# A change to a kernel

A Trainium2 kernel in Tile for eight cores. Each change is traced through the code before it is run; then its result is given, and at the end why.

## The inputs

From the reference program:

~~~python
kernel_name = 'mk_macaron_d1_jaxref_r4_2dcbd9'
~~~

The reference program's inputs, by name, type and shape, before any split over the cores:

~~~text
L0_attn_x: bfloat16 [8, 512, 512]
L0_attn_Wq: bfloat16 [512, 1024]
L0_attn_Wk: bfloat16 [512, 256]
L0_attn_Wv: bfloat16 [512, 128]
L0_attn_Wo: bfloat16 [512, 512]
L0_attn_lq1: bfloat16 [16, 32]
L0_attn_lq2: bfloat16 [16, 32]
L0_attn_lk1: bfloat16 [16, 32]
L0_attn_lk2: bfloat16 [16, 32]
L0_attn_rms_w: bfloat16 [32]
L0_ffn_router_w: bfloat16 [512, 16]
L0_ffn_router_b: bfloat16 [16]
L0_ffn_expert_w: bfloat16 [512, 512]
L0_ffn_expert_b: bfloat16 [512]
~~~

## The kernel

This version passes the check below. Parts that the changes do not touch are left out, as marked.

~~~python
import contextlib
import numpy as np
import ml_dtypes
import concourse.tile as tile
import concourse.bass as bass
from concourse import mybir
from concourse.libnrt import PhysicalAddress, get_dma_mask_from_physical, logical_to_physical_core_id
F32 = mybir.dt.float32
F16 = mybir.dt.float16
BF16 = mybir.dt.bfloat16
I32 = mybir.dt.int32
ALU = mybir.AluOpType
ACTF = mybir.ActivationFunctionType
AX = mybir.AxisListType
B, S, E, H, KVH, D = 8, 512, 512, 16, 4, 32
NE = 16
LAM_INIT = 0.8 - 0.6 * float(np.exp(-0.3 * 0))
NEG = -1e30
RG = [list(range(8))]
def input_shard_spec():
    return {"L0_attn_x": (("core_a", "core_b", "hbm"), None, None)}
def _consts():
# ... lines 23 to 68 left out
def kernel(tc, ins, outs):
# ... lines 70 to 80 left out
    with contextlib.ExitStack() as es:
        P1 = es.enter_context(tc.sbuf_pool(name="persist", bufs=1))
        W = es.enter_context(tc.sbuf_pool(name="work", bufs=2))
        W4 = es.enter_context(tc.sbuf_pool(name="work4", bufs=4))
        PE_ = es.enter_context(tc.psum_pool(name="pse", bufs=4))
        PD = es.enter_context(tc.psum_pool(name="psd", bufs=2))
        PM = es.enter_context(tc.psum_pool(name="psm", bufs=1))
        x_sb = P1.tile([128, 4, 512], BF16, name="x_sb")
        cb = P1.tile([128, cb_np.shape[1]], BF16, name="cb")
# ... lines 90 to 92 left out
        rw = P1.tile([128, 4, 16], BF16, name="rw")
        nc.scalar.dma_start(out=rw[:], in_=ins["L0_ffn_router_w"].rearrange("(c p) n -> p c n", p=128))
        rb = P1.tile([1, 16], BF16, name="rb")
        nc.scalar.dma_start(out=rb[:], in_=ins["L0_ffn_router_b"].rearrange("(o n) -> o n", o=1))
        warm = P1.tile([1, 2], F32, name="warm")
# ... lines 98 to 100 left out
        cf = P1.tile([128, cf_np.shape[1]], F32, name="cf")
        nc.sync.dma_start(out=cf[:], in_=cf_d[:])
        Wq = P1.tile([128, 4, 1024], BF16, name="Wq")
        for h in range(2):
            nc.sync.dma_start(out=Wq[:, :, 512 * h:512 * h + 512], in_=ins["L0_attn_Wq"][:, 512 * h:512 * h + 512].rearrange("(c p) n -> p c n", p=128))
        Wkv = P1.tile([128, 4, 400], BF16, name="Wkv")
# ... lines 107 to 109 left out
        rope = P1.tile([128, 4, 2, 64], F16, name="rope")
        nc.sync.dma_start(out=rope[:], in_=rope_d[:].rearrange("p (t s n) -> p t s n", t=4, s=2))
        We_t = P1.tile([128, 2048], BF16, name="We", tag="We")
        We = We_t[:, 0:2048].rearrange("p (c n) -> p c n", c=4)
        nc.sync.dma_start(out=We, in_=ins["L0_ffn_expert_w"].rearrange("(c p) n -> p c n", p=128))
        be = P1.tile([1, 512], BF16, name="be")
        nc.sync.dma_start(out=be[:], in_=ins["L0_ffn_expert_b"].rearrange("(o n) -> o n", o=1))
        cs = P1.tile([16, 388], F32, name="cs")
        nc.sync.dma_start(out=cs[:], in_=cs_d[:])
        ci = P1.tile([128, 8], I32, name="ci")
        nc.sync.dma_start(out=ci[:], in_=ci_d[:])
        c16 = P1.tile([128, 144], F16, name="c16")
        nc.sync.dma_start(out=c16[:], in_=c16_d[:])
        nc.sync.dma_start(out=cb[:, 256:], in_=cb_d[:, 256:])
        lq = P1.tile([16, 4, 32], BF16, name="lq")
        for i, nm in enumerate(["lq1", "lk1", "lq2", "lk2"]):
            nc.sync.dma_start(out=lq[:, i, :], in_=ins["L0_attn_" + nm][:, :])
        Wo = P1.tile([128, 4, 512], BF16, name="Wo")
        rmsw = P1.tile([128, 1], BF16, name="rmsw")
# ... lines 129 to 137 left out
        onecol = cf[:, 306:307]
# ... lines 139 to 149 left out
        def weight_prep():
            csr_ps = PM.tile([128, 16], F32, name="csr_ps", tag="mm")
            for c in range(4):
                nc.tensor.matmul(csr_ps[:], ones, rw[:, c, :], start=(c == 0), stop=(c == 3))
            rb_ps = PM.tile([128, 16], F32, name="rb_ps", tag="mm")
            nc.tensor.matmul(rb_ps[:], ones[0:1, :], rb[:], start=True, stop=True)
            csr = P1.tile([128, 16], F32, name="csr")
            nc.vector.tensor_scalar(out=csr[:], in0=csr_ps[:], scalar1=-1.0, scalar2=None, op0=ALU.mult)
            rbb = P1.tile([128, 16], F32, name="rbb")
            nc.vector.tensor_copy(rbb[:], rb_ps[:])
            state["csr"], state["rbb"] = csr, rbb
        def attn_prep():
            vt = P1.tile([128, 4, 4, 33], BF16, name="vt")
            nc.gpsimd.memset(vt[:], 1.0)
            kz = P1.tile([128, 4, 2, 512], F16, name="kz")
            nc.gpsimd.memset(kz[:], 0.0)
            state.update(kz=kz, vt=vt)
        def lambda_steps():
            rmsws = P1.tile([128, 1], F32, name="rmsws")
            nc.gpsimd.tensor_scalar(out=rmsws[:], in0=rmsw[:], scalar1=float(1.0 - LAM_INIT), scalar2=None, op0=ALU.mult)
            lp = W.tile([16, 2, 32], F32, name="lp")
# ... lines 171 to 173 left out
            ls = W.tile([16, 2], F32, name="ls")
            nc.vector.tensor_reduce(out=ls[:], in_=lp[:], axis=AX.X, op=ALU.add)
            le = W.tile([16, 2], F32, name="le")
            nc.scalar.activation(le[:], ls[:], ACTF.Exp)
            yield
            lamh = W.tile([16, 1], F32, name="lamh")
            nc.vector.scalar_tensor_tensor(out=lamh[:], in0=le[:, 0:1], scalar=LAM_INIT, in1=le[:, 1:2], op0=ALU.add, op1=ALU.subtract)
            lamr = W.tile([16, 4], F32, name="lamr")
            nc.vector.tensor_scalar(out=lamr[:], in0=lamoh[0:16, :], scalar1=lamh[:], scalar2=None, op0=ALU.mult)
            yield
            lam_ps = PD.tile([128, 4], F32, name="lam_ps", tag="dT")
            nc.tensor.matmul(lam_ps[:], lamsel[0:16, :], lamr[:], start=True, stop=True)
            lam = P1.tile([128, 4], F32, name="lam")
            nc.vector.tensor_copy(lam[:], lam_ps[:])
            lamc = P1.tile([128, 4, 2], F32, name="lamc")
# ... lines 189 to 191 left out
        def stats(tag):
            st = P1.tile([128, 4, 6], F32, name="st" + tag)
            state["st" + tag] = st
            mv = P1.tile([128, 4, 2], F32, name="mv" + tag)
            ve = P1.tile([128, 4], F32, name="ve" + tag)
            rstd = P1.tile([128, 4], F32, name="rstd" + tag)
            def f(t, src):
                nc.vector.bn_stats(st[:, t, :], src)
                nc.vector.bn_aggr(mv[:, t, :], st[:, t, :])
                nc.gpsimd.tensor_scalar(out=ve[:, t:t + 1], in0=mv[:, t, 1:2], scalar1=1e-5, scalar2=None, op0=ALU.add)
                nc.gpsimd.tensor_tensor(out=rstd[:, t:t + 1], in0=ve[:, t:t + 1], in1=mhalf[:, 0:1], op=ALU.pow)
            return f, mv, rstd
        def transpose_tile(sb, dst, t, eng):
            tp = PM.tile([128, 4, 128], BF16, name="tp", tag="mm")
            for c in range(4):
                nc.tensor.transpose(tp[:, c, :], sb[:, c * 128:(c + 1) * 128], ident)
            if eng is nc.scalar:
                eng.copy(dst[:, :, t * 128:(t + 1) * 128], tp[:])
            else:
                eng.tensor_copy(dst[:, :, t * 128:(t + 1) * 128], tp[:])
        class FFN:
            def __init__(self, tag):
                self.tag = tag
                self.sf, self.mv, self.rstd = stats(tag)
                self.st = state["st" + tag]
                self.Sx = P1.tile([128, 4, 16], F32, name="Sx" + tag)
                self.ST = P1.tile([16, 512], F32, name="ST" + tag, tag="ST")
            def pre_steps(self, t, l0):
                l1 = W.tile([128, 16], F32, name="l1")
                nc.vector.scalar_tensor_tensor(out=l1[:], in0=state["csr"][:], scalar=self.mv[:, t, 0:1], in1=l0, op0=ALU.mult, op1=ALU.add)
                yield
                l2 = W.tile([128, 16], F32, name="l2")
                nc.vector.scalar_tensor_tensor(out=l2[:], in0=l1[:], scalar=self.rstd[:, t:t + 1], in1=state["rbb"][:], op0=ALU.mult, op1=ALU.add)
                mx = W.tile([128, 1], F32, name="lmx")
                nc.vector.tensor_reduce(out=mx[:], in_=l2[:], axis=AX.X, op=ALU.max, negate=True)
                ex = W.tile([128, 16], F32, name="lexp")
                sm = W.tile([128, 1], F32, name="lsm")
                nc.scalar.activation(ex[:], l2[:], ACTF.Exp, bias=mx[:], scale=1.0, accum_out=sm[:])
                yield
                rs = W.tile([128, 1], F32, name="lrs")
                nc.vector.reciprocal(rs[:], sm[:])
                nc.vector.tensor_scalar(out=self.Sx[:, t, :], in0=ex[:], scalar1=rs[:], scalar2=None, op0=ALU.mult)
                stp = atb[0:16, 384:512]
                nc.tensor.transpose(stp, self.Sx[:, t, :], identf)
                yield
                nc.vector.tensor_copy(self.ST[:, t * 128:(t + 1) * 128], stp)
            def normed(self, t):
                nc.gpsimd.tensor_scalar(out=self.xn[:, t, :], in0=self.x[:, t, :], scalar1=self.mv[:, t, 0:1], scalar2=self.rstd[:, t:t + 1], op0=ALU.subtract, op1=ALU.mult)
            def turned(self, t):
                tr(self.xn[:, t, :], self.xT, t)
            def expert(self, t):
                u = PE_.tile([128, 512], F32, name="u", tag="en")
                for c in range(4):
                    nc.tensor.matmul(u[:], self.xT[:, c, t * 128:(t + 1) * 128], We[:, c, :], start=(c == 0), stop=False)
                nc.tensor.matmul(u[:], ones[0:1, :], be[:], start=False, stop=True)
                nc.scalar.mul(self.y[:, t, :], u[:], 0.5)
            def exchange(self):
                self.recv = P1.tile([16, 512], F32, name="recv" + self.tag, tag="recv")
                with tc.collective(replica_groups=RG, shared_outs=[self.recv[:]], sems=1) as cc:
                    (sem,) = cc.sems
                    inc = cc.remote_dma_broadcast_einops(self.recv[:], self.ST[:], remote_sem=sem, rearrange="R (S e) t -> S (R e) t")
                    cc.wait_inc(sem, inc, acquire=[self.recv[:]])
            def select(self, fill=lambda where: None):
                tag, recv = self.tag, self.recv
                vps = [PE_.tile([128, 512], F32, name="vps%d" % i, tag="en")[:] for i in range(2)]
                for r2 in range(2):
                    nc.tensor.matmul(vps[r2], selr[0:16, r2 * 128:(r2 + 1) * 128], recv[:], start=True, stop=True)
                vals_t = P1.tile([128, 1024], F32, name="vals" + tag, tag="vals")
# ... lines 260 to 263 left out
                NR = 6
                lo_i = P1.tile([128, NR + 1], I32, name="lo_i" + tag)
                thr_i = P1.tile([128, NR], I32, name="thr_i" + tag)
                bs_i = P1.tile([128, NR], I32, name="bs_i" + tag)
                nc.vector.memset(lo_i[:, 0:1], 0)
                for r in range(NR):
                    s = 26 - 4 * r
                    th = ci[:, 0:1] if r == 0 else thr_i[:, r:r + 1]
                    junk = P1.tile([128, 1024], BF16, name="junk", tag="dgx")
                    cnt = W.tile([128, 1], F16, name="cnt")
                    nc.vector.tensor_scalar(out=junk[:], in0=vals, scalar1=th.bitcast(F32), scalar2=0.0,
                                            op0=ALU.is_ge, op1=ALU.add, accum_out=cnt[:])
                    tot = PM.tile([128, 16], F32, name="tot", tag="mm")
# ... lines 277 to 282 left out
                    j2 = W.tile([128, 16], F32, name="j2")
                    idx = W.tile([128, 1], F32, name="idx")
# ... lines 285 to 292 left out
                tsel = W.tile([128, 2], F32, name="tsel")
                nc.vector.tensor_scalar(out=tsel[:], in0=ohe, scalar1=lo_i[:, NR:NR + 1].bitcast(F32), scalar2=None, op0=ALU.mult)
                tps = PM.tile([128, 2], F32, name="tps", tag="mm")
                nc.tensor.matmul(tps[:], pick, tsel[:], start=True, stop=True)
                tmine = P1.tile([128, 2], F32, name="tmine" + tag)
                nc.vector.tensor_copy(tmine[:], tps[:])
                tall = P1.tile([128, 8, 2], F32, name="tall" + tag)
# ... lines 300 to 304 left out
                ge = W.tile([128, 4, 16], F32, name="ge")
# ... lines 306 to 308 left out
                self.w = P1.tile([128, 4], F32, name="w" + tag)
                nc.vector.tensor_reduce(out=self.w[:], in_=ge[:], axis=AX.X, op=ALU.add)
        ET = mybir.EngineType
# ... lines 312 to 315 left out
        xrT = P1.tile([128, 4, 512], BF16, name="xrT", tag="xrT")
        lg = PM.tile([128, 4, 16], F32, name="lg1", tag="at")
        vxe = P1.tile([128, 4], F32, name="vxe")
        stdx = P1.tile([128, 4], F32, name="stdx")
        seq = [0, 1, 2, 3]
        for t in seq:
            nc.vector.bn_stats(st[:, t, :], x_sb[:, t, :])
            nc.vector.bn_aggr(mv[:, t, :], st[:, t, :])
            tp = PE_.tile([128, 4, 128], BF16, name="tpx", tag="en")
# ... lines 325 to 334 left out
        def keep_warm(n):
            wps = PD.tile([128, 512], F32, name="wps", tag="dT")
            for i in range(n):
                nc.tensor.matmul(wps[:], ident, x_sb[:, i % 4, :], start=True, stop=True)
        keep_warm(7)
        def b16(ap):
            return ap.unsqueeze(2).broadcast_to([128, 4, 16])
        xn = P1.tile([128, 4, 512], BF16, name="xn1", tag="x1a")
        def norm(eng, t):
            eng.tensor_scalar(out=xn[:, t, :], in0=x_sb[:, t, :], scalar1=mv[:, t, 0:1], scalar2=rstd[:, t:t + 1], op0=ALU.subtract, op1=ALU.mult)
        l1 = W.tile([128, 4, 16], F32, name="l1a")
# ... lines 346 to 349 left out
        mx = W.tile([128, 4], F32, name="mx4")
# ... lines 351 to 353 left out
        lgr = P1.tile([128, 4, 16], F32, name="lgr")
        nc.scalar.copy(lgr[:], lg[:])
        norm(nc.vector, 0)
        sm = W.tile([128, 4], F32, name="sm4")
        nc.vector.tensor_reduce(out=sm[:], in_=f1.Sx[:], axis=AX.X, op=ALU.add)
        nc.vector.reciprocal(sm[:], sm[:])
        nc.vector.tensor_tensor(out=f1.Sx[:], in0=f1.Sx[:], in1=b16(sm[:]), op=ALU.mult)
        stp = PM.tile([16, 4, 128], F32, name="stp1", tag="mm")
# ... lines 362 to 367 left out
        xnT = P1.tile([128, 4, 512], BF16, name="xnT", tag="xnT")
        ycT = P1.tile([128, 4, 512], BF16, name="ycT", tag="xrT")
        AB = P1.tile([128, 2, 4, 1408], F16, name="AB", tag="AB")
        y1 = P1.tile([128, 4, 512], F32, name="y1", tag="y")
        cov = P1.tile([128, 4], F32, name="cov")
        yr = P1.tile([128, 4, 16], F32, name="yr")
        sy = P1.tile([128, 2, 4], F32, name="sy")
        my = P1.tile([128, 4], F32, name="my")
        def tr(src, dst, t):
            tp = PD.tile([128, 4, 128], BF16, name="tpf", tag="dT")
            for c in range(4):
                nc.tensor.transpose(tp[:, c, :], src[:, c * 128:(c + 1) * 128], ident)
            nc.scalar.copy(dst[:, :, t * 128:(t + 1) * 128], tp[:])
        for t in range(1, 4):
            norm(nc.vector, t)
        for t in range(4):
            tr(xn[:, t, :], xnT, t)
        keep_warm(3)
        nc.gpsimd.tensor_tensor(out=stdx[:], in0=vxe[:], in1=rstd[:], op=ALU.mult)
        attn_prep()
        Rs, Ts, ycs = {}, {}, {}
        def proj(part, t, ci):
            T = ycT if part else xnT
            if ci == 0:
                Rs[part, t] = W.tile([128, 20, 64], F16, name="R", bufs=3)
            R = Rs[part, t]
            ps = PE_.tile([128, 512], F32, name="pj", tag="en")
            wn = 400 if ci == 2 else 512
            for c in range(4):
                wt = Wkv[:, c, 0:wn] if ci == 2 else Wq[:, c, 512 * ci:512 * ci + 512]
                nc.tensor.matmul(ps[:, 0:wn], T[:, c, t * 128:(t + 1) * 128], wt, start=(c == 0), stop=(c == 3))
            if ci < 2:
                nc.scalar.copy(R[:, 8 * ci:8 * ci + 8, :].rearrange("p h (a w i) -> p (h a) w i", a=2, w=2),
                               ps[:].rearrange("p (m i w) -> p m w i", i=16, w=2))
            else:
                nc.scalar.mul(R[:, 16:20, :].rearrange("p h (a w i) -> p (h a) w i", a=2, w=2),
                              ps[:, 0:256].rearrange("p (m i w) -> p m w i", i=16, w=2), float(1.0 / np.sqrt(D)))
                nc.scalar.copy(AB[:, part, t, 1280:1408], ps[:, 256:384])
                if part:
                    nc.scalar.copy(yr[:, t, :], ps[:, 384:400])
        def half(ap, w):
            return ap.rearrange("p h (a w i) -> p h a w i", a=2, w=2)[:, :, :, w, :]
        def q4(ap, a):
            return ap[:, 0:16, :].rearrange("p (g h) (a e) -> p a g h e", g=4, a=2)[:, a]
        def k4(ap):
            return ap[:, 16:20, :].rearrange("p g (a e) -> p g a e", a=2)
        def rope1(part, t):
            T1 = W.tile([128, 20, 64], F16, name="T1", bufs=3)
            T2 = W.tile([128, 20, 64], F16, name="T2", bufs=3)
            Ts[part, t] = T1, T2
            nc.vector.tensor_tensor(out=T1[:], in0=Rs[part, t][:], in1=rope[:, t, 0, :].unsqueeze(1).broadcast_to([128, 20, 64]), op=ALU.mult)
        def rope2(part, t):
            R = Rs.pop((part, t))
            T1, T2 = Ts.pop((part, t))
            sin = rope[:, t, 1, :].rearrange("p (a w i) -> p a w i", a=2, w=2)
            for w in range(2):
                nc.vector.tensor_tensor(out=half(T2[:], w), in0=half(R[:], 1 - w), in1=sin[:, :, w, :].unsqueeze(1).broadcast_to([128, 20, 2, 16]), op=ALU.mult)
            eng = nc.vector if (part, t) == (1, 3) else nc.gpsimd
            for a in range(2):
                eng.tensor_tensor(out=AB[:, part, t, 0:1024].rearrange("p (a h g e) -> p a g h e", a=2, h=4, g=4)[:, a], in0=q4(T1[:], a), in1=q4(T2[:], a), op=ALU.add)
            eng.tensor_tensor(out=AB[:, part, t, 1024:1280].rearrange("p (a g e) -> p g a e", a=2, g=4), in0=k4(T1[:]), in1=k4(T2[:]), op=ALU.add)
        def expert1(t):
            u = PD.tile([128, 512], F32, name="u1", tag="dT")
            for c in range(4):
                nc.tensor.matmul(u[:], xnT[:, c, t * 128:(t + 1) * 128], We[:, c, :], start=(c == 0), stop=False)
            nc.tensor.matmul(u[:], ones[0:1, :], be[:], start=False, stop=True)
            nc.scalar.activation(y1[:, t, :], u[:], ACTF.Copy, scale=0.5, accum_out=sy[:, 0, t:t + 1])
            sqj = W.tile([128, 512], BF16, name="sqj")
            nc.scalar.activation(sqj[:], u[:], ACTF.Square, scale=0.5, accum_out=sy[:, 1, t:t + 1])
        def centre(t):
            nc.vector.tensor_scalar(out=my[:, t:t + 1], in0=sy[:, 0, t:t + 1], scalar1=1.0 / 512, scalar2=None, op0=ALU.mult)
            ycs[t] = W.tile([128, 512], BF16, name="yc", bufs=4)
            nc.vector.tensor_scalar(out=ycs[t][:], in0=y1[:, t, :], scalar1=my[:, t:t + 1], scalar2=None, op0=ALU.subtract)
        def covar(t):
            cvj = W.tile([128, 512], BF16, name="cvj", tag="sqj")
            nc.vector.tensor_tensor_reduce(out=cvj[:], in0=xn[:, t, :], in1=ycs[t][:], scale=1.0, scalar=0.0, op0=ALU.mult, op1=ALU.add, accum_out=cov[:, t:t + 1])
        eeb = P1.tile([128, 16384], BF16, name="eeb", tag="big")
        ees = P1.tile([128, 8192], BF16, name="ees")
        order = [15, 7, 6, 14, 5, 4, 13, 3, 12, 2, 11, 1, 10, 0, 9, 8]
        def ee_view(j):
            if j >= 8:
                o = ((15 - j) % 4) * 4096
                return eeb[:, o:o + 4096].rearrange("p (g a n) -> p g a n", g=4, a=2)
            o = ((7 - j) % 4) * 2048
            return ees[:, o:o + 2048].rearrange("p (g a n) -> p g a n", g=4, a=2)
        def pad_init(j):
            n = 32 * (j + 1)
            nc.gpsimd.memset(ee_view(j)[:, :, :, n:128 * ((n + 127) // 128)], 0.0)
        peq, dvq, done = [], [], set()
        def P(name, need, f, *a):
            peq.append((name, need, f, a))
        def V(name, need, f, *a):
            dvq.append((name, need, f, a))
        def pA(t):
            for i in range(3):
                P("A%d%d" % (t, i), None, proj, 0, t, i)
        def pC(t):
            P("c%d" % t, "yc%d" % t, lambda: tr(ycs[t][:], ycT, t))
        def pB(t):
            for i in range(3):
                P("B%d%d" % (t, i), None, proj, 1, t, i)
        def pU(t):
            P("U%d" % t, None, expert1, t)
        def vR(p, t):
            V("R%d%d" % (p, t), "AB"[p] + "%d2" % t, rope1, p, t)
            V("S%d%d" % (p, t), None, rope2, p, t)
        def vA(t):
            vR(0, t)
        def vB(t):
            vR(1, t)
        def vY(t):
            V("yc%d" % t, "U%d" % t, centre, t)
        def vC(t):
            V("cv%d" % t, "U%d" % t, covar, t)
# ... lines 482 to 485 left out
        def run_v():
            name, need, f, a = dvq[0]
            if need and need not in done:
                return False
            dvq.pop(0)
            f(*a)
            done.add(name)
            return True
        def run_p():
            name, need, f, a = peq[0]
            while need and need not in done:
                if not run_v():
                    raise RuntimeError(name)
            peq.pop(0)
            f(*a)
            done.add(name)
        def lagged(k):
            if not dvq:
                return False
            need = dvq[0][1]
            if need and (need not in done or need in recent[-k:]):
                return False
            return run_v()
        recent = []
        def beat(npe, ndv, lag=1):
            for _ in range(npe):
                if peq:
                    recent.append(peq[0][0])
                    run_p()
                    if peq and peq[0][0][0] == "c" and peq[0][1] in done:
                        run_p()
            for _ in range(ndv):
                lagged(lag)
        def fill(where):
            if where == "wait":
                while peq:
                    beat(1, 1)
                while dvq:
                    run_v()
                keep_warm(8)
            elif where == "vps":
                beat(3, 1, 1)
            else:
                next(lams, None)
                beat(2, 2, 2)
                pad_init((14, 6, 13, 5, 12, 4)[where])
        while peq[0][0] != "A20":
            beat(1, 1)
        lams = lambda_steps()
        next(lams)
        f1.select(fill)
        vy = P1.tile([128, 4], F32, name="vy")
        nc.gpsimd.tensor_tensor(out=vy[:], in0=my[:], in1=my[:], op=ALU.mult)
        sqm = P1.tile([128, 4], F32, name="sqm")
# ... lines 540 to 543 left out
        al = P1.tile([128, 3, 4], F32, name="al")
# ... lines 545 to 551 left out
        qT = P1.tile([128, 2, 16, 4, 32], F16, name="qT")
        kz, vt, lam = state["kz"], state["vt"], state["lam"]
        dgx = P1.tile([128, 4, 2, 128], F16, name="dgx", tag="dgx")
# ... lines 555 to 557 left out
        def combine_k(t):
            ps = PE_.tile([128, 2, 128], F32, name="ck", tag="en")
            for a in range(2):
                for i in range(2):
                    nc.tensor.matmul(ps[:, a, :], AB[:, i, t, 1024 + 128 * a:1152 + 128 * a], dgx[:, t, i, :], start=(i == 0), stop=(i == 1))
            for g in range(4):
                pg = slice(32 * g, 32 * g + 32)
                dst = kz[pg, g, :, 128 * t:128 * t + 128]
                if t % 2:
                    nc.vector.tensor_copy(dst, ps[pg, :, :])
                else:
                    nc.scalar.copy(dst, ps[pg, :, :])
        def combine_q(t, a, pool, tag):
            ps = pool.tile([128, 4, 128], F32, name="cq", tag=tag)
            for h in range(4):
                o = 512 * a + 128 * h
                for i in range(2):
                    nc.tensor.matmul(ps[:, h, :], AB[:, i, t, o:o + 128], dgx[:, t, i, :], start=(i == 0), stop=(i == 1))
            dst = qT[:, a, 4 * t:4 * t + 4, :, :]
            src = ps[:].rearrange("p h (j q) -> p j h q", q=32)
            if a:
                nc.scalar.copy(dst, src)
            else:
                nc.vector.tensor_copy(dst, src)
        def combine_v():
            ps = PD.tile([128, 4, 128], F32, name="cv", tag="dT")
            for t in range(4):
                for i in range(2):
                    nc.tensor.matmul(ps[:, t, :], dgx[:, t, i, :], AB[:, i, t, 1280:1408], start=(i == 0), stop=(i == 1))
            nc.scalar.copy(vt[:, :, :, 0:32], ps[:].rearrange("p t (g d) -> p t g d", g=4))
# ... lines 588 to 591 left out
        def combine_rest():
            for t in (1, None, 2, 0):
                if t is None:
                    combine_v()
                    yield
                else:
                    for a in range(2):
                        combine_q(t, a, PD, "dT")
                        yield
        x1 = y1
        nbase = P1.tile([128, 4, 16], F32, name="nbase")
        WoT = P1.tile([128, 4, 4, 128], BF16, name="WoT", tag="xrT")
        Wor = P1.tile([128, 4, 16], BF16, name="Wor")
        def router_side():
            nb = W.tile([128, 4, 16], F32, name="nb")
            for t in range(4):
                nc.vector.scalar_tensor_tensor(out=nb[:, t, :], in0=csr[:], scalar=my[:, t:t + 1], in1=yr[:, t, :], op0=ALU.mult, op1=ALU.subtract)
            for t in range(4):
                nc.vector.scalar_tensor_tensor(out=nbase[:, t, :], in0=nb[:, t, :], scalar=f1.w[:, t:t + 1], in1=lgr[:, t, :], op0=ALU.mult, op1=ALU.subtract)
            yield
            for h in range(4):
                tp = PM.tile([128, 4, 128], BF16, name="tpw", tag="mm")
                for c in range(4):
                    nc.tensor.transpose(tp[:, c, :], Wo[:, h, 128 * c:128 * c + 128], ident)
                yield
                nc.vector.tensor_copy(WoT[:, h], tp[:])
                yield
            wps = PM.tile([128, 4, 16], F32, name="wor_ps", tag="mm")
            for h in range(4):
                for c in range(4):
                    nc.tensor.matmul(wps[:, h, :], WoT[:, h, c, :], rw[:, c, :], start=(c == 0), stop=(c == 3))
            yield
            nc.vector.tensor_copy(Wor[:], wps[:])
        def residual():
            for t in range(4):
                nc.gpsimd.tensor_scalar(out=x1[:, t, :], in0=y1[:, t, :], scalar1=f1.w[:, t:t + 1], scalar2=None, op0=ALU.mult)
                yield
                nc.gpsimd.tensor_tensor(out=x1[:, t, :], in0=x1[:, t, :], in1=x_sb[:, t, :], op=ALU.add)
                yield
        x2 = P1.tile([128, 4, 512], F32, name="x2", tag="Wq")
        Z2all = P1.tile([128, 16, 4], F32, name="Z2all")
        Zall = P1.tile([128, 16, 4, 2], F32, name="Zall")
        lamc = state["lamc"]
        f2 = FFN("f2")
        J = {}
        ans = P1.tile([128, 4, 4, 4, 32], BF16, name="ans", tag="xnT")
        atb = PM.tile([128, 512], F32, name="atb", tag="at")
        slots = [0]
        def att_view():
            slots[0] ^= 1
            o = 132 * slots[0]
            return atb[:, o:o + 132].rearrange("p (g d) -> p g d", g=4)
        def units(j):
            k = 4 if j < 4 else 2 if j < 8 else 1
            return [list(range(g, g + k)) for g in range(0, 4, k)]
        def s1a(j, gs):
            n = 32 * (j + 1)
            k = len(gs)
            if gs[0] == 0:
                J[j] = dict(nmx=W4.tile([128, 4, 2], F32, name="nmxf", bufs=8), ee=ee_view(j))
            d = J[j]
            d["en%d" % gs[0]] = en = []
            for a in range(2):
                e = PE_.tile([128, k, 512 // k], F32, name="en", tag="en")
# ... lines 656 to 659 left out
        def s1max(j, gs):
            d = J[j]
            n = 32 * (j + 1)
            g0, k = gs[0], len(gs)
            for a, m in ((0, min(n, 64)), (1, n)):
                nc.vector.tensor_reduce(out=d["nmx"][:, g0:g0 + k, a], in_=d["en%d" % g0][a][:, :, 0:m], axis=AX.X, op=ALU.max, negate=True)
                yield
        def s1b(j, gs):
            d = J[j]
            n = 32 * (j + 1)
            en = d["en%d" % gs[0]]
            for a in range(2):
                for i, g in enumerate(gs):
                    nc.scalar.activation(d["ee"][:, g, a, 0:n], en[a][:, i, 0:n], ACTF.Exp, bias=d["nmx"][:, g, a:a + 1], scale=1.0, accum_out=Zall[:, j, g, a:a + 1])
        def small(j):
            d = J[j]
            ee = d["ee"]
            d["rz"] = rz = W4.tile([128, 4, 2], F32, name="rzf", bufs=8)
# ... lines 678 to 680 left out
            es = W.tile([128, 4, 2, 32], F32, name="es")
            nc.gpsimd.tensor_tensor(out=es[:], in0=ee[:, :, :, 0:32], in1=rz[:].unsqueeze(3).broadcast_to([128, 4, 2, 32]), op=ALU.mult)
            ds = W.tile([128, 4, 32], F32, name="ds", bufs=3)
# ... lines 684 to 686 left out
            d["dg"] = dg = W4.tile([128, 4, 128], BF16, name="dg")
# ... lines 688 to 690 left out
            d["nM"] = nM = W4.tile([128, 4], F32, name="nMf", bufs=8)
# ... lines 692 to 696 left out
        def prep_t(j, gs):
            d = J[j]
            n = 32 * (j + 1)
            npad = 128 * ((n + 127) // 128)
            k = len(gs)
            d["t%d" % gs[0]] = t_ = W4.tile([128, k, 512 // k], BF16, name="t_")
            wait_s2.append((j, gs))
            for i, g in enumerate(gs):
                nc.vector.tensor_scalar(out=t_[:, i, 0:npad], in0=d["ee"][:, g, 1, 0:npad], scalar1=d["rz"][:, g, 1:2], scalar2=d["nM"][:, g:g + 1], op0=ALU.mult, op1=ALU.add)
                yield
        def s2(j, gs):
            d = J[j]
            nch = (j + 4) // 4
            k = len(gs)
            ee, dg, t_ = d["ee"], d["dg"], d["t%d" % gs[0]]
            d["dT"] = dT = PD.tile([128, k, 4 // k, 128], F32, name="dT", tag="dT")
            for i, g in enumerate(gs):
                for ch in range(nch):
                    last = ch == nch - 1
                    cs = slice(128 * ch, 128 * ch + 128)
                    nc.tensor.matmul(dT[:, i, ch, :], ee[:, g, 0, cs], dg[:, g, :], start=True, stop=False)
                    nc.tensor.matmul(dT[:, i, ch, :], t_[:, i, cs], ident, start=False, stop=not last)
                    if last:
                        nc.tensor.matmul(dT[:, i, ch, :], mk[:, j % 4, :], ident, start=False, stop=True)
        def s2a(j, gs):
            d = J[j]
            nch = (j + 4) // 4
            k = len(gs)
            d["PT%d" % gs[0]] = PT = W4.tile([128, k, 4 // k, 128], BF16, name="PT")
            nc.scalar.activation(PT[:, :, 0:nch, :], d["dT"][:, :, 0:nch, :], ACTF.Exp)
        def s2b(j, gs):
            d = J[j]
            nch = (j + 4) // 4
            PT = d["PT%d" % gs[0]]
            if gs[0] == 0:
                d["att"] = att_view()
            for i, g in enumerate(gs):
                for ch in range(nch):
                    nc.tensor.matmul(d["att"][:, g, :], PT[:, i, ch, :], vt[:, ch, g, :], start=(ch == 0), stop=(ch == nch - 1))
        def slow1(j, g):
            n = 32 * (j + 1)
            if g == 0:
                J[j] = dict(nmx=W4.tile([128, 4, 2], F32, name="nmx"), Z=W4.tile([128, 4, 2], F32, name="Z"), ee=[])
# ... lines 740 to 743 left out
            tiles = [PE_.tile([128, 512], F32, name="en", tag="en")[:, 0:n] for a in range(2)]
            for a in range(2):
                nc.tensor.matmul(tiles[a], qT[:, a, j, :, :].rearrange("p h q -> p (h q)"), kz[:, g, a, 0:n], start=True, stop=False)
                nc.tensor.matmul(tiles[a][:, n - 32:n], ident, m32, start=False, stop=True)
            for a in range(2):
                nc.vector.tensor_reduce(out=d["nmx"][:, g, a:a + 1], in_=tiles[a], axis=AX.X, op=ALU.max, negate=True)
            for a in range(2):
                nc.scalar.activation(ee[:, a, 0:n], tiles[a], ACTF.Exp, bias=d["nmx"][:, g, a:a + 1], scale=1.0, accum_out=d["Z"][:, g, a:a + 1])
            nc.gpsimd.tensor_tensor(out=ee[:, 0, n - 32:n], in0=ee[:, 0, n - 32:n], in1=m32f, op=ALU.add)
            d["ee"].append(ee)
        def slow_small(j):
            d = J[j]
            Z = d["Z"]
            d["rz"] = rz = W4.tile([128, 4, 2], F32, name="rz")
            nc.vector.reciprocal(rz[:], Z[:])
            d["c"] = c_ = W4.tile([128, 4], F32, name="cc_")
            zl = W4.tile([128, 4], F32, name="zl")
            nc.gpsimd.tensor_tensor(out=zl[:], in0=Z[:, :, 0], in1=lam[:], op=ALU.mult)
            nc.gpsimd.tensor_tensor(out=c_[:], in0=zl[:], in1=rz[:, :, 1], op=ALU.mult)
            d["M"] = W4.tile([128, 4], F32, name="M")
            d["att"] = att_view()
        def slow2(j, g):
# ... lines 766 to 770 left out
            if gi == 0:
                d["dT"] = PD.tile([128, 2, 4, 128], BF16, name="dT", tag="dT")
                d["PT"] = W.tile([128, 2, 4, 128], BF16, name="PTs", tag="R", bufs=3)
            dT, PT, ee, M, rz = d["dT"], d["PT"], d["ee"][g], d["M"], d["rz"]
            dd = W.tile([128, 512], BF16, name="dd", tag="T1", bufs=3)
            e1c = W.tile([128, 512], BF16, name="e1c", tag="T1", bufs=3)
            (nc.gpsimd if j < 8 else nc.vector).tensor_scalar(out=e1c[:, 0:n], in0=ee[:, 1, 0:n], scalar1=d["c"][:, g:g + 1], scalar2=None, op0=ALU.mult)
            nc.vector.tensor_tensor(out=dd[:, 0:n], in0=ee[:, 0, 0:n], in1=e1c[:, 0:n], op=ALU.subtract)
            nc.vector.tensor_reduce(out=M[:, g:g + 1], in_=dd[:, 0:n], axis=AX.X, op=ALU.max)
            dn = W.tile([128, 512], BF16, name="dn", tag="T2", bufs=3)
            if npad > n:
                nc.gpsimd.memset(dn[:, n:npad], NEG)
            nc.vector.tensor_scalar(out=dn[:, 0:n], in0=dd[:, 0:n], scalar1=M[:, g:g + 1], scalar2=rz[:, g, 0:1], op0=ALU.subtract, op1=ALU.mult)
            for ch in range(nch):
# ... lines 785 to 791 left out
        T = {}
        def light(j, drain=lambda: False):
            t = j // 4
            av = W.tile([128, 4, 33], F32, name="av", bufs=3)
            nc.vector.tensor_copy(av[:], J[j]["att"])
            del J[j]
            sq = W.tile([128, 4, 32], F32, name="sq", tag="ds", bufs=3)
            (nc.vector if drain() else nc.gpsimd).tensor_tensor(out=sq[:], in0=av[:, :, 0:32], in1=av[:, :, 0:32], op=ALU.mult)
            z2 = W4.tile([128, 4], F32, name="z2")
            nc.vector.scalar_tensor_tensor(out=z2[:], in0=av[:, :, 32], scalar=1e-8, in1=av[:, :, 32], op0=ALU.mult, op1=ALU.mult)
            yield "lag"
            ss = W4.tile([128, 4], F32, name="ss")
            nc.vector.tensor_reduce(out=ss[:], in_=sq[:], axis=AX.X, op=ALU.add)
            yield
            nc.vector.scalar_tensor_tensor(out=ss[:], in0=ss[:], scalar=1.0 / 32, in1=z2[:], op0=ALU.mult, op1=ALU.add)
            nc.gpsimd.tensor_tensor(out=ss[:], in0=ss[:], in1=mhalf[:, 0:4], op=ALU.pow)
            nc.gpsimd.tensor_copy(Z2all[:, j, :], av[:, :, 32])
            yield "lag"
            if not drain():
                yield "lag"
            nc.vector.tensor_tensor(out=ans[:, t, j % 4], in0=av[:, :, 0:32], in1=ss[:].unsqueeze(2).broadcast_to([128, 4, 32]), op=ALU.mult)
            T[t] = T.get(t, 0) + 1
            yield
        def s3(t):
            an = ans[:, t]
            aT = PM.tile([128, 4, 4, 32], BF16, name="aT", tag="mm")
            for jj in range(4):
                nc.tensor.transpose(aT[:, jj, :, :].rearrange("p h q -> p (h q)"), an[:, jj, :, :].rearrange("p g d -> p (g d)"), ident)
            yield
            aTs = W.tile([128, 4, 4, 32], BF16, name="aTs", tag="yc", bufs=4)
            nc.vector.tensor_scalar(out=aTs[:].rearrange("p h j q -> p j h q"), in0=aT[:], scalar1=state["rmsws"][:], scalar2=None, op0=ALU.mult)
            yield
            lg2 = atb[:, 264 + 16 * (t % 2):280 + 16 * (t % 2)]
            for h in range(4):
                nc.tensor.matmul(lg2, aTs[:, h, :, :].rearrange("p j q -> p (j q)"), Wor[:, h, :], start=(h == 0), stop=(h == 3))
            op = PM.tile([128, 512], F32, name="op", tag="mm")
            for h in range(4):
                nc.tensor.matmul(op[:], aTs[:, h, :, :].rearrange("p j q -> p (j q)"), Wo[:, h, :], start=(h == 0), stop=(h == 3))
            yield
            l0 = W.tile([128, 16], F32, name="l0")
            nc.vector.tensor_tensor(out=l0[:], in0=lg2, in1=nbase[:, t, :], op=ALU.subtract)
            nc.vector.tensor_tensor(out=x2[:, t, :], in0=op[:], in1=x1[:, t, :], op=ALU.add)
            yield
            f2.sf(t, x2[:, t, :])
            yield
            yield from f2.pre_steps(t, l0[:])
        ready, wait_s2, wait_av, smalls, lights, heavy = [], [], [], [], [], []
        sides = [combine_rest(), router_side(), residual()]
        def slot(nxt, cur):
            s2u = wait_s2.pop(0) if wait_s2 else None
            if nxt:
                s1a(*nxt)
            if s2u:
                s2(*s2u)
            if cur:
                s1b(*cur)
            if s2u:
                s2a(*s2u)
            avu = wait_av.pop(0) if wait_av else None
            if avu:
                s2b(*avu)
            lanes = []
            if nxt:
                lanes.append(s1max(*nxt))
            lanes += smalls + lights
            if avu and avu[1][-1] == 3:
                ln = light(avu[0], lambda: not (todo or smalls or ready))
                next(ln)
                lights.append(ln)
            if ready and len(wait_s2) < 2:
                lanes.append(prep_t(*ready.pop(0)))
            for sd in list(sides):
                if next(sd, "end") == "end":
                    sides.remove(sd)
            left = 4 if not nxt else 2 if len(heavy) > 1 else 1
            while lanes or (heavy and left):
                for ln in list(lanes):
                    r = next(ln, "end")
                    if r == "end":
                        for q in (smalls, lights):
                            if ln in q:
                                q.remove(ln)
                        for t in [t for t in T if T[t] == 4]:
                            del T[t]
                            heavy.append(s3(t))
                    if r is not None:
                        lanes.remove(ln)
                if heavy and left:
                    left -= 1
                    if next(heavy[0], "end") == "end":
                        heavy.pop(0)
            if cur and cur[1][-1] == 3:
                smalls.append(small(cur[0]))
            if s2u:
                wait_av.append(s2u)
        todo = [(j, u) for j in order for u in units(j)]
        s1a(*todo[0])
        for _ in s1max(*todo[0]):
            pass
        while todo:
            u = todo.pop(0)
            slot(todo[0] if todo else None, u)
        while smalls or ready or wait_s2 or wait_av or lights or heavy:
            slot(None, None)
        manual.close()
        ok1 = W.tile([128, 128], F32, name="ok1")
        zf = Zall[:].rearrange("p a b c -> p (a b c)")
        nc.vector.tensor_scalar(out=ok1[:], in0=zf, scalar1=1e-30, scalar2=None, op0=ALU.is_ge)
        okc = W.tile([128, 2], F32, name="okc")
        nc.vector.tensor_scalar(out=zf, in0=zf, scalar1=1e20, scalar2=None, op0=ALU.is_le)
        nc.vector.tensor_tensor(out=ok1[:], in0=ok1[:], in1=zf, op=ALU.mult)
        nc.vector.tensor_reduce(out=okc[:, 0:1], in_=ok1[:], axis=AX.X, op=ALU.add)
        z2v = Z2all[:]
        ok2 = W.tile([128, 2, 16, 4], F32, name="ok2")
        nc.vector.tensor_scalar(out=ok2[:, 0], in0=z2v, scalar1=1e-15, scalar2=None, op0=ALU.is_ge)
        nc.vector.tensor_scalar(out=ok2[:, 1], in0=z2v, scalar1=1e16, scalar2=None, op0=ALU.is_le)
        nc.vector.tensor_tensor(out=ok2[:, 0], in0=ok2[:, 0], in1=ok2[:, 1], op=ALU.mult)
        nc.vector.tensor_reduce(out=okc[:, 1:2], in_=ok2[:, 0], axis=AX.XY, op=ALU.add)
        okp = PM.tile([1, 2], F32, name="okp", tag="mm")
        nc.tensor.matmul(okp[:], onecol, okc[:], start=True, stop=True)
        oks = W.tile([1, 1], F32, name="oks")
        nc.vector.tensor_reduce(out=oks[:], in_=okp[:], axis=AX.X, op=ALU.add)
        bad = W.tile([1, 1], I32, name="bad")
        nc.vector.tensor_scalar(out=bad[:], in0=oks[:], scalar1=float(128 * 192) - 0.5, scalar2=None, op0=ALU.is_lt)
        badr = nc.values_load(bad[:], min_val=0, max_val=1)
        with tc.If(badr == 1):
            for j in range(17):
# ... lines 919 to 934 left out
        f2.y = P1.tile([128, 4, 512], F32, name="yf2", tag="AB")
        f2.x = x2
        f2.xn = P1.tile([128, 4, 512], BF16, name="xn2", tag="x1a")
        f2.xT = P1.tile([128, 4, 512], BF16, name="xnT2", tag="xrT")
        for t in range(2):
            f2.normed(t)
        def fill2(r):
            if r in ("wait", "vps"):
                return
            if r < 2:
                f2.normed(r + 2)
            if r < 4:
                f2.turned(r)
            if 1 <= r < 5:
                f2.expert(r - 1)
        f2.select(fill2)
        x3 = P1.tile([128, 4, 512], BF16, name="x3", tag="x_sb")
# ... lines 952 to 954 left out
        every = P1.tile([128, 8, 4, 512], BF16, name="every", tag="big")
        with tc.collective(replica_groups=RG, shared_outs=[every[:]], sems=4) as cc:
            for arm in tc.SwitchCoreId([mybir.EngineType.Pool]):
                rank = arm.logical % 8
                if not rank:
                    cc.wait_entry_barrier(synchronizes=[every[:]])
                phys = [PhysicalAddress.from_phys(logical_to_physical_core_id(arm.logical - rank + r, arm.node_id_4), node_id=arm.node_id_4) for r in range(8)]
                for t in range(4):
                    if rank:
                        cc.remote_dma(every[:, rank, t, :], x3[:, t, :], remote_sem=cc.sems[t], pid=phys[0].pnc, routing_id=phys[0].rid,
                                      dma_engine_mask=get_dma_mask_from_physical(phys[rank].phys, phys[0].phys))
                    else:
                        inc = sum(get_dma_mask_from_physical(phys[r].phys, phys[0].phys).bit_count() for r in range(1, 8))
                        cc.wait_inc(cc.sems[t], inc, acquire=[every[:, :, t, :]])
# ... lines 969 to 973 left out
~~~

## The check

Each version is built for the chip and then run in the instruction-level simulator with its race detector on. The run must end, and the outputs must be finite and agree with the reference within bounds. A version can fail by a data race, a semaphore race, a deadlock, NaN or inf, wrong values, a read of memory that it has not written, or a refusal by the build. The simulator fills memory that was never written with NaN and refuses most reads of bytes that still belong to an earlier tile. Tile gives a tile its slot at its first write; tiles of one tag take their slots in the order in which the code first writes them, while other ready work may be reordered; a deadlock over slots is found when the kernel is built. The race detector takes semaphore waits and drains, with what follows from them, as order. Queue order serves between TensorE's matmuls and transposes, except in the row-tile case below; on another engine it does not order a compute instruction's write after an earlier compute instruction's read, whatever the distance. It also counts as data races, when nothing orders them, two engines on one PSUM bank and 32-partition quadrant, reads included; two matmuls from different row tiles of one tiling mode into one bank and quadrant; and two Pool instructions in which different Q7 cores both read or both write the same 16 partitions, the cores being counted from each operand's start partition. A wait on an engine's compute instruction covers its earlier compute instructions. Most reads of SBUF or PSUM bytes last written under another tensor's name are refused, padding included.

## Change 1, to the kernel above

~~~diff
--- before.py
+++ after.py
@@ -443,7 +443,7 @@
             nc.vector.tensor_tensor_reduce(out=cvj[:], in0=xn[:, t, :], in1=ycs[t][:], scale=1.0, scalar=0.0, op0=ALU.mult, op1=ALU.add, accum_out=cov[:, t:t + 1])
         eeb = P1.tile([128, 16384], BF16, name="eeb", tag="big")
         ees = P1.tile([128, 8192], BF16, name="ees")
-        order = [15, 7, 6, 14, 5, 4, 13, 3, 12, 2, 11, 1, 10, 0, 9, 8]
+        order = [15, 7, 6, 14, 5, 4, 13, 3, 2, 12, 1, 0, 11, 10, 9, 8]
         def ee_view(j):
             if j >= 8:
                 o = ((15 - j) % 4) * 4096
@@ -790,13 +790,14 @@
                     for ch in range(nch):
                         nc.tensor.matmul(d["att"][:, gg, :], PT[:, k, ch, :], vt[:, ch, gg, :], start=(ch == 0), stop=(ch == nch - 1))
         T = {}
+        slow, z2done = [], []
         def light(j, drain=lambda: False):
             t = j // 4
             av = W.tile([128, 4, 33], F32, name="av", bufs=3)
             nc.vector.tensor_copy(av[:], J[j]["att"])
             del J[j]
             sq = W.tile([128, 4, 32], F32, name="sq", tag="ds", bufs=3)
-            (nc.vector if drain() else nc.gpsimd).tensor_tensor(out=sq[:], in0=av[:, :, 0:32], in1=av[:, :, 0:32], op=ALU.mult)
+            (nc.vector if drain() and not slow else nc.gpsimd).tensor_tensor(out=sq[:], in0=av[:, :, 0:32], in1=av[:, :, 0:32], op=ALU.mult)
             z2 = W4.tile([128, 4], F32, name="z2")
             nc.vector.scalar_tensor_tensor(out=z2[:], in0=av[:, :, 32], scalar=1e-8, in1=av[:, :, 32], op0=ALU.mult, op1=ALU.mult)
             yield "lag"
@@ -806,6 +807,7 @@
             nc.vector.scalar_tensor_tensor(out=ss[:], in0=ss[:], scalar=1.0 / 32, in1=z2[:], op0=ALU.mult, op1=ALU.add)
             nc.gpsimd.tensor_tensor(out=ss[:], in0=ss[:], in1=mhalf[:, 0:4], op=ALU.pow)
             nc.gpsimd.tensor_copy(Z2all[:, j, :], av[:, :, 32])
+            z2done.append(j)
             yield "lag"
             if not drain():
                 yield "lag"
@@ -827,6 +829,8 @@
             op = PM.tile([128, 512], F32, name="op", tag="mm")
             for h in range(4):
                 nc.tensor.matmul(op[:], aTs[:, h, :, :].rearrange("p j q -> p (j q)"), Wo[:, h, :], start=(h == 0), stop=(h == 3))
+            if not (todo or smalls or ready or wait_s2 or wait_av or slow):
+                keep_warm(10)
             yield
             l0 = W.tile([128, 16], F32, name="l0")
             nc.vector.tensor_tensor(out=l0[:], in0=lg2, in1=nbase[:, t, :], op=ALU.subtract)
@@ -835,7 +839,38 @@
             f2.sf(t, x2[:, t, :])
             yield
             yield from f2.pre_steps(t, l0[:])
-        ready, wait_s2, wait_av, smalls, lights, heavy = [], [], [], [], [], []
+        bad = W.tile([1, 1], I32, name="bad")
+        def check():
+            ok1 = W.tile([128, 128], F32, name="ok1")
+            zf = Zall[:].rearrange("p a b c -> p (a b c)")
+            nc.vector.tensor_scalar(out=ok1[:], in0=zf, scalar1=1e-30, scalar2=None, op0=ALU.is_ge)
+            okc = W.tile([128, 2], F32, name="okc")
+            ok3 = W.tile([128, 128], F32, name="ok3")
+            nc.vector.tensor_scalar(out=ok3[:], in0=zf, scalar1=1e28, scalar2=None, op0=ALU.is_le)
+            yield
+            nc.vector.tensor_tensor(out=ok1[:], in0=ok1[:], in1=ok3[:], op=ALU.mult)
+            yield
+            nc.vector.tensor_reduce(out=okc[:, 0:1], in_=ok1[:], axis=AX.X, op=ALU.add)
+            while len(z2done) < 16:
+                yield "lag"
+            z2v = Z2all[:]
+            ok2 = W.tile([128, 2, 16, 4], F32, name="ok2")
+            nc.vector.tensor_scalar(out=ok2[:, 0], in0=z2v, scalar1=1e-15, scalar2=None, op0=ALU.is_ge)
+            nc.vector.tensor_scalar(out=ok2[:, 1], in0=z2v, scalar1=1e16, scalar2=None, op0=ALU.is_le)
+            yield
+            nc.vector.tensor_tensor(out=ok2[:, 0], in0=ok2[:, 0], in1=ok2[:, 1], op=ALU.mult)
+            yield
+            nc.vector.tensor_reduce(out=okc[:, 1:2], in_=ok2[:, 0], axis=AX.XY, op=ALU.add)
+            yield
+            okp = atb[0:1, 300:302]
+            nc.tensor.matmul(okp, onecol, okc[:], start=True, stop=True)
+            yield "lag"
+            oks = W.tile([1, 1], F32, name="oks")
+            nc.vector.tensor_reduce(out=oks[:], in_=okp, axis=AX.X, op=ALU.add)
+            yield
+            nc.vector.tensor_scalar(out=bad[:], in0=oks[:], scalar1=float(128 * 192) - 0.5, scalar2=None, op0=ALU.is_lt)
+            yield
+        ready, wait_s2, wait_av, smalls, lights, heavy, checks = [], [], [], [], [], [], []
         sides = [combine_rest(), router_side(), residual()]
         def slot(nxt, cur):
             s2u = wait_s2.pop(0) if wait_s2 else None
@@ -853,7 +888,7 @@
             lanes = []
             if nxt:
                 lanes.append(s1max(*nxt))
-            lanes += smalls + lights
+            lanes += smalls + lights + checks
             if avu and avu[1][-1] == 3:
                 ln = light(avu[0], lambda: not (todo or smalls or ready))
                 next(ln)
@@ -874,6 +909,8 @@
                         for t in [t for t in T if T[t] == 4]:
                             del T[t]
                             heavy.append(s3(t))
+                        if ln in checks:
+                            checks.remove(ln)
                     if r is not None:
                         lanes.remove(ln)
                 if heavy and left:
@@ -891,29 +928,17 @@
         while todo:
             u = todo.pop(0)
             slot(todo[0] if todo else None, u)
-        while smalls or ready or wait_s2 or wait_av or lights or heavy:
+        warmed = False
+        while smalls or ready or wait_s2 or wait_av or lights or heavy or checks:
+            if not (smalls or checks or warmed) and len(ready) < 2:
+                checks.append(check())
+            if not (ready or wait_s2 or wait_av or warmed):
+                keep_warm(6)
+                warmed = True
             slot(None, None)
         manual.close()
-        ok1 = W.tile([128, 128], F32, name="ok1")
-        zf = Zall[:].rearrange("p a b c -> p (a b c)")
-        nc.vector.tensor_scalar(out=ok1[:], in0=zf, scalar1=1e-30, scalar2=None, op0=ALU.is_ge)
-        okc = W.tile([128, 2], F32, name="okc")
-        nc.vector.tensor_scalar(out=zf, in0=zf, scalar1=1e20, scalar2=None, op0=ALU.is_le)
-        nc.vector.tensor_tensor(out=ok1[:], in0=ok1[:], in1=zf, op=ALU.mult)
-        nc.vector.tensor_reduce(out=okc[:, 0:1], in_=ok1[:], axis=AX.X, op=ALU.add)
-        z2v = Z2all[:]
-        ok2 = W.tile([128, 2, 16, 4], F32, name="ok2")
-        nc.vector.tensor_scalar(out=ok2[:, 0], in0=z2v, scalar1=1e-15, scalar2=None, op0=ALU.is_ge)
-        nc.vector.tensor_scalar(out=ok2[:, 1], in0=z2v, scalar1=1e16, scalar2=None, op0=ALU.is_le)
-        nc.vector.tensor_tensor(out=ok2[:, 0], in0=ok2[:, 0], in1=ok2[:, 1], op=ALU.mult)
-        nc.vector.tensor_reduce(out=okc[:, 1:2], in_=ok2[:, 0], axis=AX.XY, op=ALU.add)
-        okp = PM.tile([1, 2], F32, name="okp", tag="mm")
-        nc.tensor.matmul(okp[:], onecol, okc[:], start=True, stop=True)
-        oks = W.tile([1, 1], F32, name="oks")
-        nc.vector.tensor_reduce(out=oks[:], in_=okp[:], axis=AX.X, op=ALU.add)
-        bad = W.tile([1, 1], I32, name="bad")
-        nc.vector.tensor_scalar(out=bad[:], in0=oks[:], scalar1=float(128 * 192) - 0.5, scalar2=None, op0=ALU.is_lt)
         badr = nc.values_load(bad[:], min_val=0, max_val=1)
+        slow.append(1)
         with tc.If(badr == 1):
             for j in range(17):
                 for g in range(4):
@@ -932,6 +957,7 @@
         manual = contextlib.ExitStack()
         manual.enter_context(tc.manual_schedule(engines={ET.PE, ET.Activation, ET.DVE, ET.Pool}))
         f2.exchange()
+        keep_warm(8)
         f2.y = P1.tile([128, 4, 512], F32, name="yf2", tag="AB")
         f2.x = x2
         f2.xn = P1.tile([128, 4, 512], BF16, name="xn2", tag="x1a")
~~~

### Trace

1. Hunks in order.
 - `order`: 2 now precedes 12, and 1 and 0 precede 11. It touches `eeb`/`ees` quarters and the lifetimes of tags `dg`, `ds`, `av`.
 - `light`: new lists `slow`, `z2done`; the engine choice for `sq` gets `and not slow`; `z2done.append(j)`.
 - `s3`: `keep_warm(10)` under a condition, PSUM tag "dT".
 - `check()`: the guard becomes a generator; new tile `ok3`; `okp` moves to `atb[0:1, 300:302]`; bound 1e20 becomes 1e28; `bad` is allocated earlier.
 - `slot`: `checks` joins the lanes and is removed at its end.
 - Drain loop: `check()` is appended and `keep_warm(6)` issued once; the old block is removed; `slow.append(1)` comes before the `If`.
 - After `f2.exchange()`: `keep_warm(8)`.

2. Exp buffers. Last units of each j, counting one unit per slot: 15 ends at 3, 7 at 5, 6 at 7, 14 at 11, 5 at 13, 4 at 15, 13 at 19, 3 at 20, 2 at 21, 12 at 25, 1 at 26, 0 at 27, 11 at 31, 10 at 35, 9 at 39, 8 at 43. `ee_view` pairs 7→3, 6→2, 5→1, 4→0 and 15→11, 14→10, 13→9, 12→8. Let `small` take D slots. The first j has four units, so unit i gets `prep_t` at slot i+4+D and `s2` at i+5+D. For 6→2, `s2` of 6 ends at 12+D while `s1b(2)` is at 21; for 4→0 it is 20+D against 27; for 12→8, 30+D against 40. With a D of a few slots, every read is traced before the overwrite, and both are on one tile, so dependencies follow.

3. Padding. `s2` reads whole 128-column chunks. j=2 has n=96 and reads to 128 in the quarter where j=6 wrote 224 columns. j=1 and j=0 follow 5 and 4 (192 and 160 columns). Each pair keeps its predecessor, so the padding is finite data from the same tile, and `mk[:, j % 4, :]` is added on the last chunk. The contents of `mk` are left out, but the change alters neither pairing nor chunk.

4. Slots under the denser order. Is `av` (bufs=3) exhausted? A `light` copies at slot L, reduces at L+1, lags at L+2 and makes its last read at L+3. The L values are the ends plus a constant, so the densest runs are 13, 3, 2 (19, 20, 21), then 12, 1, 0 (25, 26, 27), then 11 at 31. At the third of a run, three are live; the next comes four slots later, when the first three are past L+3 or just reading. For 2→12 the gap is four slots, after the reads of 13, 3 and 2. Three buffers suffice exactly.

5. `dg` has four buffers, allocated at slot e+c with c at most D, and last read by `s2` at e+5+D, which is traced at the top of that slot. A new one overlaps ends no more than 4+D-c back. With D-c up to 2, the largest sets are {15, 19, 20, 21}, {19, 20, 21, 25}, {20, 21, 25, 26}, {21, 25, 26, 27} and {25, 26, 27, 31}: four, which fits. A fifth needs D-c of 3. The yields of `small` are left out, so D-c stays open.

6. Tag "ds" has three buffers, shared by `ds` and `sq`. `sq` lives from L to the lanes of L+1, so two `sq` overlap in a run such as 13, 3, 2. At the same time the smalls of 1 and 0 may run (slots 27 to 29 when D is 2). Four live tiles need both `ds` held across yields together with both `sq`. Lines 684 to 686 are left out, so this stays open as a possible slot deadlock, not a shown one.

7. The `mm` bank (bufs=1). `router_side` has ten yields, so it ends around slot 10. The first group to complete is 4 to 7, whose last unit ends at 15, so `s3` starts later. Only `heavy[0]` advances, so `aT` and `op` of two groups never interleave. `okp` no longer uses this tag, which removes a possible clash with a live `op`.

8. Does `okp` in `atb` hit other columns? Attention views end at 264, `lg2` covers 264 to 296, and `stp` starts at 384. Columns 300:302 are free. Its `start=True` clears written-bits over the bank and the first quadrant, as the Trainium skill's PSUM page states, bits only. That would damage an open group. The groups in `s2b` and `lg2` are each traced in one go with no yield between matmuls, and TensorE writes land in issue order, so no group is open. Reads of `atb` by VectorE against TensorE writes are same-tile, so Tile orders them by bank.

9. Is `check()` created exactly once before `bad` is read? `if not (smalls or checks or warmed) and len(ready) < 2` stands before the `warmed` assignment. The danger is `warmed` set while `small(8)` still runs. Drain starts at slot 44, and `small(8)` ends in slot 43+D. Units of 9 are prepared at 40+D to 43+D, so `ready` or `wait_s2` is occupied all that time. Then the four units of 8 enter `ready`; when it falls to one, `check()` is appended, with `wait_s2` still occupied. Only once: it waits on `len(z2done) < 16`, and the light of 8 starts in the slot that pops the last `wait_av`; the next loop top sets `warmed` while `checks` is non-empty. No second `check()` follows.

10. Does `check()` end and read written bytes? All 16 j pass `light`, so `z2done` reaches 16 and the loop `or checks` drains. `Zall` is complete, since the last `s1b` is at slot 43. `Z2all` of each j is written just before its append. `ok1`, `ok3`, `okc[:, 0:1]`, `ok2` and `okc[:, 1:2]` are written before use. 128 plus 64 flags per partition is the 192 of the threshold. An "end" return removes it from both `checks` and `lanes`. `ok3` adds 1 KiB over two buffers. The wider bound merely admits larger finite sums; the original values of `Zall` are no longer overwritten.

11. `keep_warm`. It reads `x_sb` and `ident`, both loaded. The tile `x3` takes tag `x_sb` only after `f2.select`, later than the `keep_warm(8)`. `wps` uses tag "dT": each `s2` is followed by its `s2a` in the same slot before lanes run, and `combine_rest` tiles are consumed at once, so a slot comes free by instructions already traced. The bank's earlier ACT reader is waited for through the slot release. Nothing reads `wps`, and each matmul starts afresh.

12. Fallback. `slow.append(1)` is a Python step before `tc.If`, so a `light` or `s3` traced inside keeps Pool for `sq` and skips warming. `bad` is written on VectorE before `values_load`, which reads the same tile.

13. Weighing. The riskiest new access is `okp` in the shared bank `atb`, closed by the free columns 300:302 and by groups traced without a break. The remaining doubt is the "ds" and `dg` slot count under the denser order, which rests on left-out lines; if it fails, a build deadlock would come first. The forecast is a pass.

Verdict before the run: it passes the check (chance of passing: 77 in 100).

### Result

The version passed the check.

## Why change 1 passed

A near version read memory that it had not written, or went out of bounds:

~~~text
concourse.bass_interp.WorkerFailure: Worker process crashed during simulation: 1 (exit code 1), 2 (exit code 1), 3 (exit code 1), 4 (exit code 1), 5 (exit code 1), 6 (exit code 1), 7 (exit code 1), 8 (exit code 1)
Worker 1 raised RuntimeError: Attempt to read data for sbuf tensor Z2all_848 (id: 137) accessed memory that's partially uninitialized
(The other workers' errors are in this exception's `raised`, and on stderr.)
~~~

From that version to this one:

~~~diff
--- before.py
+++ after.py
@@ -791,5 +791,5 @@
                         nc.tensor.matmul(d["att"][:, gg, :], PT[:, k, ch, :], vt[:, ch, gg, :], start=(ch == 0), stop=(ch == nch - 1))
         T = {}
-        slow = []
+        slow, z2done = [], []
         def light(j, drain=lambda: False):
             t = j // 4
@@ -808,4 +808,5 @@
             nc.gpsimd.tensor_tensor(out=ss[:], in0=ss[:], in1=mhalf[:, 0:4], op=ALU.pow)
             nc.gpsimd.tensor_copy(Z2all[:, j, :], av[:, :, 32])
+            z2done.append(j)
             yield "lag"
             if not drain():
@@ -851,5 +852,5 @@
             yield
             nc.vector.tensor_reduce(out=okc[:, 0:1], in_=ok1[:], axis=AX.X, op=ALU.add)
-            while lights or wait_av:
+            while len(z2done) < 16:
                 yield "lag"
             z2v = Z2all[:]
~~~

The easiest place to break is the read `z2v = Z2all[:]`, which now stands in `check()`, a generator started while attention units are still in flight. `check()` is started when `len(ready) < 2`, before the last units of j=8 have reached `s2b`. Tile can order the VectorE read only after writes traced earlier, so every `nc.gpsimd.tensor_copy(Z2all[:, j, :], av[:, :, 32])` must come first in the trace. That rule follows from how Tile records dependencies, and the message agrees with it.

In the near version the gate was `while lights or wait_av`. `slot` pops `wait_av` before the lanes run and appends `s2u` to it only afterwards, so a unit in flight is in neither list. The light of 9 ends at most three slots after it starts, and the light of 8 starts four slots after it. In that gap the gate opened and the tensor was read with a column missing, likely j=8. The simulator reported `Z2all_848` as "partially uninitialized".

The passing version counts the writes themselves: `z2done.append(j)` stands directly after the copy, and `while len(z2done) < 16` opens only when all 16 are traced. In the kernel before the change, the guard stood after the drain loop, so all lights had ended.

On a chip. No chip run of this version is shown, and a pass in the simulator leaves that open.

The trace in hindsight. The forecast was right. Step 10 decided it: `z2done` reaches 16, and each append follows its `Z2all` write. Step 9 adds that `check()` is created once, while units of 8 are still pending. Step 13 ranked the `okp` access in `atb` as riskiest, although the near version failed at the `Z2all` gate that step 10 had closed. Steps 5 and 6 left `dg` and "ds" open because parts of `small` are left out; the run settles that no slot deadlock arises in this build. Step 3 rested on left-out `mk`, but the pairing of j values is unchanged.

To carry over. When a check over a whole tile is moved into a software pipeline, gate its read on a count of the writes already traced. Empty work lists are no substitute where an item popped from one list is put on the next only later in the same step.
